# A change to a kernel

A Trainium2 kernel in raw Bass. Each change is traced through the code before it is run; then its result is given, and at the end why.

## The inputs

From the reference program:

~~~python
kernel_name = 'mk_macaron_d1_jaxref_r2_e80290'
_drawn_inputs = setup_inputs
def setup_inputs(seed: int=0):
    np.random.seed(seed)
    _w = jnp.asarray
    def _L0_attn_setup():
        import jax, jax.numpy as jnp
        import numpy as np
        N_HEAD = 16
        EPS = 1e-06
        def _linear_attention(q, k, v):
            B, H, D = (q.shape[1], q.shape[2], q.shape[3])
            def step(carry, qkv_t):
                S, z = carry
                qt, kt, vt = qkv_t
                S = S + kt[..., :, None] * vt[..., None, :]
                z = z + kt
                num = jnp.einsum('bhi,bhij->bhj', qt, S)
                den = jnp.sum(qt * z, axis=-1, keepdims=True)
                return ((S, z), num / (den + EPS))
            S0 = jnp.zeros((B, H, D, D), q.dtype)
            z0 = jnp.zeros((B, H, D), q.dtype)
            _, y = jax.lax.scan(step, (S0, z0), (q, k, v))
            return y
        key = jax.random.key(seed)
        k1, k2, k3 = jax.random.split(key, 3)
        B, T, C = (2, 1024, 512)
        x = jax.random.normal(k1, (B, T, C), dtype=jnp.float32)
        w_attn = jax.random.normal(k2, (C, 3 * C), dtype=jnp.float32) * 0.02
        w_proj = jax.random.normal(k3, (C, C), dtype=jnp.float32) * 0.02
        return {'x': x, 'w_attn': w_attn, 'w_proj': w_proj}
    _L0_attn_in = _L0_attn_setup()
    def _L0_ffn_setup():
        import jax, jax.numpy as jnp
        import numpy as np
        D_MODEL = 512
        M = 64
        INNER = 16
        key = jax.random.key(seed)
        ks = jax.random.split(key, 9)
        def init(k, shape, fan_in):
            bound = 1.0 / np.sqrt(fan_in)
            return jax.random.uniform(k, shape, jnp.float32, -bound, bound)
        x = jax.random.normal(ks[0], (16, 2048, D_MODEL), dtype=jnp.float32)
        Win = init(ks[1], (D_MODEL, M), D_MODEL)
        bin_ = init(ks[2], (M,), D_MODEL)
        W1 = init(ks[3], (M, INNER), 1)
        b1 = init(ks[4], (M, INNER), 1)
        W2 = init(ks[5], (M, INNER), INNER)
        b2 = init(ks[6], (M,), INNER)
        Wout = init(ks[7], (M, D_MODEL), M)
        bout = init(ks[8], (D_MODEL,), M)
        return {'x': x, 'Win': Win, 'bin_': bin_, 'W1': W1, 'b1': b1, 'W2': W2, 'b2': b2, 'Wout': Wout, 'bout': bout}
    _L0_ffn_in = _L0_ffn_setup()
    _d = {'L0_attn_x': _L0_attn_in['x'], 'L0_attn_w_attn': _L0_attn_in['w_attn'], 'L0_attn_w_proj': _L0_attn_in['w_proj'], 'L0_ffn_Win': _L0_ffn_in['Win'], 'L0_ffn_bin_': _L0_ffn_in['bin_'], 'L0_ffn_W1': _L0_ffn_in['W1'], 'L0_ffn_b1': _L0_ffn_in['b1'], 'L0_ffn_W2': _L0_ffn_in['W2'], 'L0_ffn_b2': _L0_ffn_in['b2'], 'L0_ffn_Wout': _L0_ffn_in['Wout'], 'L0_ffn_bout': _L0_ffn_in['bout']}
    _x0 = _d['L0_attn_x']
    _d['L0_attn_x'] = jax.random.normal(jax.random.fold_in(jax.random.key(seed), 1), (16, 1024, 512), dtype=_x0.dtype)
    del _x0
    return _d
def setup_inputs(seed=0):
    import zlib
    import numpy as np
    out = dict(_drawn_inputs(seed))
    spreads = {}
    factors = {'L0_ffn_bin_': 8.0}
    for name, (base, spread) in spreads.items():
        noise = np.random.default_rng([zlib.crc32(name.encode()), seed]).standard_normal(out[name].shape)
        drawn = base * np.exp(spread * noise) if base else spread * noise
        out[name] = jnp.asarray(drawn.astype(out[name].dtype))
    for name, factor in factors.items():
        out[name] = (out[name] * factor).astype(out[name].dtype)
    return out
~~~

## The kernel

This version passes the check below. Parts that the changes do not touch are left out, as marked.

~~~python
from contextlib import ExitStack
import concourse.bass as bass
from concourse import mybir
F32 = mybir.dt.float32
F32R = mybir.dt.float32r
ALU = mybir.AluOpType
ACT = mybir.ActivationFunctionType
P = 128
TILES = 4
BLK = P * TILES
SLOTS = 5
D = 32
# ... lines 13 to 15 left out
HB = BLK // 2
LN_EPS, EPS = 1e-5, 1e-6
L1, L3, L2 = 0, 1, 2
QPOS = {0: 1, 1: 2, 3: 3, 2: 4}
class Waits:
    def __init__(self, eng):
        self.eng, self.passed = eng, {}
    def wait_ge(self, sem, value):
        if value > self.passed.get(id(sem), 0):
            self.passed[id(sem)] = value
            self.eng.wait_ge(sem, value)
def f32(ap):
    return ap.bitcast(F32)
def macaron_kernel(nc, x, w_attn, w_proj, Win, bin_, W1, b1, W2, b2, Wout, bout, out):
    B, T, C = x.shape
    NB = B * T // BLK
    PER = T // BLK
    assert C == 512 and W1.shape == (M, INNER) and T == 2 * BLK
    xv = x.rearrange("b t c -> (b t) c").rearrange("(k q p) c -> k p q c", q=TILES, p=P)
    ov = out.rearrange("b t c -> (b t) c").rearrange("(k q p) c -> k p q c", q=TILES, p=P)
    ctx = ExitStack()
    with ctx:
        def sb(name, shape, dt=F32):
            return ctx.enter_context(nc.sbuf_tensor(name, shape, dt))
        def sem(name):
            return ctx.enter_context(nc.semaphore(name))
        wa_h, wa_l = sb("wa_h", [P, KC, 3 * C], F32R), sb("wa_l", [P, KC, 3 * C], F32R)
        wp_h, wp_l = sb("wp_h", [P, KC, C], F32R), sb("wp_l", [P, KC, C], F32R)
# ... lines 44 to 51 stand in the diff
        res = [sb(f"res{i}", [P, TILES, C]) for i in range(SLOTS)]
        xhat = [sb(f"xhat{i}", [P, C]) for i in range(4)]
        xh, xl = sb("xh", [P, KC, BLK], F32R), sb("xl", [P, KC, BLK], F32R)
        qT, kT = sb("qT", [P, 4, BLK]), sb("kT", [P, 4, BLK])
        v = sb("v", [P, TILES, C])
        A = sb("A", [P, 4, 4, P])
        ktok = [sb(f"ktok{i}", [P, C]) for i in range(2)]
        S = sb("S", [P, 4, P])
        yh = [sb(f"yh{i}", [P, 4, P], F32R) for i in range(2)]
        yl = [sb(f"yl{i}", [P, 4, P], F32R) for i in range(2)]
        ffs, fft = sb("ffs", [P, 2, HB]), sb("fft", [P, HB])
# ... lines 63 to 83 stand in the diff
        s_ch, s_yhf, s_ylf, s_fi, s_ft, s_fs, s_bias, s_fo, s_fadd = (
            [sem(f"s_{n}{i}") for i in range(2)]
            for n in ("ch", "yhf", "ylf", "fi", "ft", "fs", "bias", "fo", "fadd"))
# ... lines 87 to 94 stand in the diff
        s_qS, s_num, s_yh, s_yl, s_up, s_S, s_po, s_x2 = (
            sem(f"s_{n}") for n in ("qS", "num", "yh", "yl", "up", "S", "po", "x2"))
        def mid(j):
            return 0 <= j < NB
# ... lines 99 to 104 left out
        def nth_read(b, t):
            return 7 * (b // PER) + TILES * (b % PER) + t
        def nth_update(b, t):
            return 7 * (b // PER) + TILES * (b % PER) + t + 1
        def updates(b, t):
            return not (b % PER == PER - 1 and t == TILES - 1)
# ... lines 111 to 116 left out
        EARLY, LATE = (0, 1, 2, 3, 5, 6, 7), (5, 6, 7)
        def emptied(kind, b, i):
            if kind == "bout":
                return s_hbout, 1
            if kind in ("q", "k"):
                return s_elu[kind == "k"], 4 * b + (QPOS[i] if kind == "q" else i + 1)
            if kind in ("c0", "c1"):
                return s_ylf[kind == "c1"], 4 * b + i + 1
            if kind in ("o0", "o1"):
# ... lines 126 to 132 stand in the diff
                k = ring[n % len(ring)]
                spot[kind, b, i] = k, came.get(k)
                came[k] = emptied(kind, b, i)
        give(EARLY, [("bout", 0, 0)] + [("c1", 0, c) for c in range(4)] + [("c1", 1, c) for c in range(4)]
             + [("o1", 0, t) for t in range(4)] + [("xT", 0, t) for t in range(4)] + [("o1", 1, t) for t in range(4)])
        before_scores = {}
        for j in range(NB + 2):
            def there(*products):
                return [(kind, b, i) for kind, b, i in products
                        if 0 <= b < NB and not (kind in ("c1", "o1") and b < 2) and not (kind == "xT" and b == 0)
# ... lines 143 to 153 stand in the diff
                             ("o1", f, 2), ("o1", f, 3)))
            if mid(j):
# ... lines 156 to 162 stand in the diff
        ALL_SMALL = 16 * 10
        block = ctx.enter_context(nc.Block())
        @block.sync
        def _(eng):
# ... lines 167 to 174 left out
            eng.dma_start(wo_st[0:M, :], Wout).then_inc(s_wo, 16)
            eng.dma_start(wo_st[M:P, :], Wout).then_inc(s_wo, 16)
            load(1)
            for dst, src in ((w1c, W1), (b1c, b1), (w2c, W2)):
                for h in range(2):
                    eng.dma_start(dst[M * h:M * h + M, :], src).then_inc(s_small, 16)
# ... lines 181 to 187 stand in the diff
            eng.dma_start(wp_st, w_proj.rearrange("(k p) n -> p k n", p=P)).then_inc(s_wp, 16)
            load(2)
            load(3)
            load(4)
            for b in range(NB):
                e.wait_ge(s_fadd[0], 4 * b + TILES)
# ... lines 194 to 198 left out
                e.wait_ge(s_st[b % SLOTS], 16 * (b // SLOTS + 1))
        @block.gpsimd
        def _(eng):
# ... lines 202 to 210 stand in the diff
                              base=0, pattern=[[-1, P]], channel_multiplier=1).then_inc(s_const, 1)
# ... lines 212 to 220 stand in the diff
                eng.tensor_scalar(nmr[:, n, :], mv[:, n, :, 1], LN_EPS, None, ALU.add).then_inc(s_ve[n], 1)
                e.wait_ge(s_ve[n], b + 1)
                eng.tensor_tensor(rstd[:, n, :], nmr[:, n, :], mhalf[:, :], ALU.pow).then_inc(s_pw[n], 1)
            def weights_lo(n):
                if n == "p":
                    e.wait_ge(s_whi, 6)
                    eng.tensor_tensor(wp_l[:, :, :], wp_st, f32(wp_h[:, :, :]), ALU.subtract).then_inc(s_walo, 1)
                else:
                    w = slice(n * C, n * C + C)
                    e.wait_ge(s_whi, 2 + WALO[n])
                    eng.tensor_tensor(wa_l[:, :, w], wa_st[n][:, :, :], f32(wa_h[:, :, w]), ALU.subtract).then_inc(s_walo, 1)
            def bias(half, b, t):
                n = L1 if half else L3
                e.wait_ge(s_xn[n], 4 * b + TILES)
                e.wait_ge(s_hbout, 1)
# ... lines 236 to 255 stand in the diff
                eng.tensor_tensor(A[:, h, :, :], A[:, h, :, :], tri[:, :].unsqueeze(1).to_broadcast([P, 4, P]),
                                  ALU.mult).then_inc(s_am[h], 1)
            rstds(L1, 0)
            rstds(L1, 1)
            for b in range(2):
                for t in range(TILES):
                    bias(1, b, t)
            weights_lo(1)
            weights_lo(0)
            rstds(L2, 0)
            weights_lo(2)
# ... lines 267 to 291 stand in the diff
                    bias(1, j + 2, 0)
                if mid(j):
                    mask(j, 1, 0)
                    mask(j, 1, 2)
                    mask(j, 2, 0)
                if last(j):
                    bias(0, j - 1, 0)
# ... lines 299 to 302 left out
                if last(j):
                    bias(0, j - 1, 1)
                    bias(0, j - 1, 2)
                if pre(j):
                    bias(1, j + 2, 1)
                if last(j):
                    bias(0, j - 1, 3)
                if pre(j):
                    bias(1, j + 2, 2)
                    bias(1, j + 2, 3)
# ... lines 313 to 317 left out
        def _(eng):
            e = Waits(eng)
            def copy(dst, src, done):
                eng.activation(dst, src, ACT.Copy).then_inc(done, 1)
            def normalise(n, b, t):
# ... lines 323 to 335 left out
                eng.activation(xhat[t][:, :], res[b % SLOTS][:, t, :], ACT.Identity,
                               bias=nmr[:, n, t:t + 1], scale=rstd[:, n, t:t + 1]).then_inc(s_xn[n], 1)
            def chunk(half, b, c):
# ... lines 339 to 349 left out
                copy(yh[o][:, :, :], bank[spot[f"c{half}", b, c][0]][:, :].rearrange("p (g t) -> p g t", g=4), s_yhf[half])
            def ff_shift(half, b):
# ... lines 352 to 355 left out
                for s in range(2):
                    here, there_ = slice(M * s, M * s + M), slice(M - M * s, 2 * M - M * s)
                    w = slice(HB * s, HB * s + HB)
                    eng.activation(fft[here, :], bank[NUM][there_, w], ACT.Identity,
                                   bias=binc[there_, 0:1]).then_inc(s_ft[half], 1)
            def hidden(j, i, lo, hi):
# ... lines 362 to 367 left out
                eng.activation(ffr[i % 2][:, lo:hi, :], ffs[:, lo:hi, :], ACT.Relu,
                               bias=b1c[:, i:i + 1], scale=w1c[:, i:i + 1]).then_inc(s_hr, 1)
            def gates(j, lo, hi):
                for s in range(2):
                    here = slice(M * s, M * s + M)
# ... lines 373 to 375 left out
                    copy(gate[here, lo:hi, s, :], acc[here, lo:hi, :], s_gh)
            def channels(b, t):
                e.wait_ge(s_xT, 4 * b + t + 1)
                e.wait_ge(s_pv, 4 * b)
                src = bank[spot["xT", b, t][0]][:, :].rearrange("p (c t) -> p c t", c=KC)
                copy(xh[:, :, t * P:t * P + P], src, s_xTh)
            def project(b, which, g):
                dst = (qT, kT)[which]
                k = spot["qk"[which], b, g][0]
                n = 4 * b + (g + 1 if which else QPOS[g])
                e.wait_ge(s_p[which], n)
                e.wait_ge(s_walo, WALO[which])
                e.wait_ge(s_kt, 4 * b)
# ... lines 389 to 402 stand in the diff
                if b:
                    if updates(b - 1, t):
                        e.wait_ge(s_up, nth_update(b - 1, t))
                    else:
                        e.wait_ge(s_num, 4 * (b - 1) + t + 1)
                copy(v[:, t, :], bank[spot["v", b, t][0]][:, :], s_v)
            def key(b, t):
# ... lines 410 to 413 left out
                copy(ktok[t % 2][:, :], bank[spot["key", b, t][0]][:, :], s_ktok)
            def score(b, t, h):
                e.wait_ge(s_num, 4 * b + t)
                e.wait_ge(s_walo, 4)
                e.wait_ge(s_sc[h], 4 * b + t + 1)
                copy(A[:, h, :, :], bank[h][:, :].rearrange("p (g i) -> p g i", g=4), s_ac[h // 2])
            def ysplit(b, t):
# ... lines 421 to 423 left out
                    e.wait_ge(s_po, 4 * b + t - 1)
                else:
                    e.wait_ge(s_fi[0], 4 * (b - 1) + t + 3)
# ... lines 427 to 434 stand in the diff
            copy(wo_h[:, :], wo_st, s_whi)
            e.wait_ge(s_mbout, 1)
            eng.activation(hbout[:, :], bank[spot["bout", 0, 0][0]][:, :], ACT.Copy, scale=0.5).then_inc(s_hbout, 1)
            for b in range(2):
                for t in range(TILES):
# ... lines 440 to 445 left out
                for s in range(2):
                    here, there_ = slice(M * s, M * s + M), slice(M - M * s, 2 * M - M * s)
                    w = slice(HB * s, HB * s + HB)
                    eng.activation(fft[here, :], bank[NUM][there_, w], ACT.Identity,
                                   bias=binc[there_, 0:1]).then_inc(s_ft[1], 1)
            e.wait_ge(s_wa[1], 16)
            copy(wa_h[:, :, C:2 * C], wa_st[1][:, :, :], s_whi)
            e.wait_ge(s_fs[1], 4)
            for i in range(INNER):
                e.wait_ge(s_hm, i - 1)
                eng.activation(ffr[i % 2][:, :, :], ffs[:, :, :], ACT.Relu,
                               bias=b1c[:, i:i + 1], scale=w1c[:, i:i + 1]).then_inc(s_hr, 1)
            for s in range(2):
                here = slice(M * s, M * s + M)
                e.wait_ge(s_hm, INNER)
                copy(gate[here, :, s, :], acc[here, :, :], s_gh)
            e.wait_ge(s_wa[0], 16)
            copy(wa_h[:, :, 0:C], wa_st[0][:, :, :], s_whi)
            for t in range(TILES):
                normalise(L2, 0, t)
            for t in range(TILES):
                channels(0, t)
            e.wait_ge(s_wa[2], 16)
            copy(wa_h[:, :, 2 * C:], wa_st[2][:, :, :], s_whi)
            e.wait_ge(s_wp, 16)
            copy(wp_h[:, :, :], wp_st, s_whi)
            for j in range(NB + 2):
# ... lines 473 to 486 left out
                    normalise(L3, j - 1, 3)
                if mid(j):
                    project(j, 1, 0)
# ... lines 490 to 497 stand in the diff
                    project(j, 1, 2)
# ... lines 499 to 514 stand in the diff
                    ff_shift(0, j - 1)
                if pre(j):
                    normalise(L1, j + 2, 2)
# ... lines 518 to 539 stand in the diff
                    normalise(L2, j + 1, 0)
                    normalise(L2, j + 1, 1)
                hid_all(0, 1, 2)
# ... lines 543 to 557 left out
                if mid(j):
                    score(j, 1, 0)
                    key(j, 2)
# ... lines 561 to 586 left out
                if mid(j):
                    ysplit(j, 3)
                    key(j, 3)
        @block.vector
        def _(eng):
            e = Waits(eng)
            def stats(n, b, t):
# ... lines 594 to 600 left out
                if t == TILES - 1:
                    e.wait_ge(s_pw[n], b + 1)
                    e.wait_ge(s_ag[n], 4 * b + TILES)
                    eng.scalar_tensor_tensor(nmr[:, n, :], mv[:, n, :, 0], -1.0, rstd[:, n, :],
                                             ALU.mult, ALU.mult).then_inc(s_nmr[n], 1)
            def stats_of_sum(n, b, t):
                e.wait_ge(s_x2 if n == L3 else s_fadd[1], 4 * b + t + 1)
                stats(n, b, t)
            def lo_part(dst, src, hi, done):
                eng.tensor_tensor(dst, src, f32(hi), ALU.subtract).then_inc(done, 1)
            def chunk(half, b, c):
# ... lines 612 to 615 left out
                lo_part(yl[o][:, :, :], bank[spot[f"c{half}", b, c][0]][:, :].rearrange("p (g t) -> p g t", g=4),
                        yh[o][:, :, :], s_ylf[half])
            def ff_add(half, b):
                e.wait_ge(s_ft[half], 2 * b + 2)
                for s in range(2):
                    here, w = slice(M * s, M * s + M), slice(HB * s, HB * s + HB)
# ... lines 622 to 625 left out
                    eng.tensor_tensor(ffs[here, 1 if half == 1 and b != 0 else 0, :], bank[NUM][here, w], fft[here, :],
                                      ALU.add).then_inc(s_fs[half], 1)
            def hidden(j, i, lo, hi):
                r = ffr[i % 2]
                e.wait_ge(s_hr, hid(j, i))
                if i == 0:
                    e.wait_ge(s_small, ALL_SMALL)
                    e.wait_ge(s_gl, gat(j - 1, 1))
                    eng.tensor_scalar(acc[:, lo:hi, :], r[:, lo:hi, :], w2c[:, 0:1], b2c[:, 0:1],
                                      ALU.mult, ALU.add).then_inc(s_hm, 1)
                else:
                    e.wait_ge(s_hm, hid(j, i) - 1)
                    eng.scalar_tensor_tensor(acc[:, lo:hi, :], r[:, lo:hi, :], w2c[:, i:i + 1], acc[:, lo:hi, :],
                                             ALU.mult, ALU.add).then_inc(s_hm, 1)
            def gates(j, lo, hi):
                for s in range(2):
                    here, there_ = slice(M * s, M * s + M), slice(M - M * s, 2 * M - M * s)
# ... lines 643 to 645 left out
            def ff_out(half, b, t):
# ... lines 647 to 649 left out
                eng.scalar_tensor_tensor(r[:, t, :], bank[spot[f"o{half}", b, t][0]][:, :], 0.5, r[:, t, :],
                                         ALU.mult, ALU.add).then_inc(s_fadd[half], 1)
            def channels(b, t):
                e.wait_ge(s_xTh, 4 * b + t + 1)
                w = slice(t * P, t * P + P)
                lo_part(xl[:, :, w], bank[spot["xT", b, t][0]][:, :].rearrange("p (c t) -> p c t", c=KC),
                        xh[:, :, w], s_xTl)
            def project(b, which, g):
                dst = (qT, kT)[which]
                n = 4 * b + (g + 1 if which else QPOS[g])
                e.wait_ge(s_exp[which], n)
                eng.scalar_tensor_tensor(dst[:, g, :], bank[spot["qk"[which], b, g][0]][:, :], 0.0, dst[:, g, :],
                                         ALU.max, ALU.add).then_inc(s_elu[which], 1)
# ... lines 663 to 679 stand in the diff
                e.wait_ge(s_walo, 4)
                e.wait_ge(s_sc[h], 4 * b + t + 1)
                eng.tensor_tensor(A[:, h, :, :], bank[h][:, :].rearrange("p (g i) -> p g i", g=4),
                                  tri[:, :].unsqueeze(1).to_broadcast([P, 4, P]), ALU.mult).then_inc(s_am[h], 1)
            def ysplit(b, t):
                o = t % 2
                e.wait_ge(s_yh, 4 * b + t + 1)
                lo_part(yl[o][:, :, :], bank[NUM][:, :].rearrange("p (g i) -> p g i", g=4), yh[o][:, :, :], s_yl)
            def update(b, t):
                src = bank[spot["up", b, t][0]][:, 0:P].rearrange("p (g n) -> p g n", g=4)
                e.wait_ge(s_up, nth_update(b, t))
                e.wait_ge(s_const, 4)
                e.wait_ge(s_qS, nth_read(b, t))
                e.wait_ge(s_S, nth_update(b, t) - 1)
                for h in range(4):
                    d = slice(D * h, D * h + D)
                    if reads_none(b, t):
                        op = eng.tensor_copy(S[d, :, d], src[d, :, :])
                    else:
                        op = eng.tensor_tensor(S[d, :, d], src[d, :, :], S[d, :, d], ALU.add)
                    if h == 3:
                        op.then_inc(s_S, 1)
            def outer(b, t):
                r = res[b % SLOTS]
                e.wait_ge(s_po, 4 * b + t + 1)
                eng.tensor_tensor(r[:, t, :], bank[spot["y", b, t][0]][:, :], r[:, t, :], ALU.add).then_inc(s_x2, 1)
                stats_of_sum(L3, b, t)
            e.wait_ge(s_whi, 1)
            lo_part(win[:, :, M:P], win_st, win[:, :, 0:M], s_wlo)
            e.wait_ge(s_whi, 2)
            lo_part(wo_l[:, :], wo_st, wo_h[:, :], s_wlo)
            for t in range(TILES):
                stats(L1, 0, t)
            for b in range(2):
                if b == 0:
                    for t in range(TILES):
# ... lines 716 to 722 left out
            for b in range(2):
                for t in range(TILES):
                    ff_out(1, b, t)
                    stats_of_sum(L2, b, t)
                if b == 0:
                    for t in range(TILES):
                        channels(0, t)
            for j in range(NB + 2):
# ... lines 731 to 745 left out
                if mid(j):
                    zsum(j, 0)
# ... lines 748 to 754 left out
                if mid(j):
                    project(j, 1, 2)
                    zsum(j, 1)
# ... lines 758 to 773 stand in the diff
                    project(j, 1, 3)
                    zsum(j, 3)
                if pre(j):
# ... lines 777 to 790 stand in the diff
                    ff_out(0, j - 2, 2)
                hid_all(0, 1, 2)
# ... lines 793 to 860 left out
        def _(eng):
            e = Waits(eng)
            def take(kind, b, i):
                k, ready = spot[kind, b, i]
                if ready:
                    e.wait_ge(*ready)
                return bank[k]
            def split3(o, pairs, first=True, final=True):
                n = 3 * len(pairs)
                i = 0
                for lh, ll, rh, rl in pairs:
                    for l, r in ((lh, rh), (lh, rl), (ll, rh)):
                        i += 1
                        op = eng.matmul(o, l, r, start=first and i == 1, stop=final and i == n)
                return op
            def chunk(half, b, c):
                n = L1 if half else L3
                o = take(f"c{half}", b, c)
                e.wait_ge(s_const, 7)
                for t in range(TILES):
                    e.wait_ge(s_xn[n], 4 * b + t + 1)
                    op = eng.transpose(o[:, t * P:t * P + P], xhat[t][:, c * P:c * P + P], ident[:, :])
                op.then_inc(s_ch[half], 1)
            def ff_in(half, b, c):
# ... lines 885 to 895 left out
                e.wait_ge(s_wlo, 1)
                e.wait_ge(s_ylf[half], 4 * b + c + 1)
                eng.matmul(bank[NUM][:, :], win[:, c, :], yh[o][:, :, :].rearrange("p g t -> p (g t)"),
                           start=c == 0, stop=False)
                eng.matmul(bank[NUM][:, :], win[:, c, :], yl[o][:, :, :].rearrange("p g t -> p (g t)"),
                           start=False, stop=c == KC - 1).then_inc(s_fi[half], 1)
            def ff_out(half, b, t, of):
                o = take(f"o{half}", b, t)
                e.wait_ge(s_gl, gat(of, 1))
                e.wait_ge(s_wlo, 2)
                s, w = t // 2, slice(t % 2 * P, t % 2 * P + P)
# ... lines 907 to 909 left out
            def channels(b, t):
                o = take("xT", b, t)
                e.wait_ge(s_xn[L2], 4 * b + t + 1)
                e.wait_ge(s_const, 7)
                for c in range(KC):
                    op = eng.transpose(o[:, c * P:c * P + P], xhat[t][:, c * P:c * P + P], ident[:, :])
                op.then_inc(s_xT, 1)
            def project(b, which, g):
                o = take("qk"[which], b, g)
                col = which * C + g * P
                e.wait_ge(s_walo, WALO[which])
# ... lines 921 to 932 stand in the diff
                e.wait_ge(s_walo, WALO[2])
                op = split3(o[:, :], [(xh[:, c, w], xl[:, c, w], wa_h[:, c, 2 * C:], wa_l[:, c, 2 * C:])
                                      for c in (2 * part, 2 * part + 1)], part == 0, part == 1)
                if part:
                    op.then_inc(s_pv, 1)
            def key(b, t):
                o = take("key", b, t)
                e.wait_ge(s_elu[1], 4 * b + 4)
                e.wait_ge(s_const, 7)
                w = slice(t * P, t * P + P)
                for g in range(4):
                    op = eng.transpose(o[:, g * P:g * P + P], kT[:, g, w], ident[:, :])
                op.then_inc(s_kt, 1)
            def scores(b, t, part):
                w = slice(t * P, t * P + P)
                heads = (0, 1) if part < 2 else (2, 3)
                if part % 2 == 0:
                    for h in heads:
                        if t == 0:
                            if before_scores[b][h]:
# ... lines 953 to 959 stand in the diff
                        op = eng.matmul(bank[h][:, g * P:g * P + P], kT[d, g, w], qT[d, g, w], start=True, stop=True)
                        if g == 3:
                            op.then_inc(s_sc[h], 1)
            def attend(b, t):
                w = slice(t * P, t * P + P)
                num = bank[NUM]
                first = reads_none(b, t)
# ... lines 967 to 972 left out
                if not first:
                    pb, pt = (b, t - 1) if t else (b - 1, TILES - 1)
                    e.wait_ge(s_S, nth_update(pb, pt))
                    for g in range(4):
                        op = eng.matmul(num[:, g * P:g * P + P], S[:, g, :], qT[:, g, w], start=g == 0, stop=False,
# ... lines 978 to 981 left out
                e.wait_ge(s_v, 4 * b + t + 1)
                for g in range(4):
                    for h in range(4):
                        d = slice(D * h, D * h + D)
                        op = eng.matmul(num[d, g * P:g * P + P], v[:, t, (4 * g + h) * D:(4 * g + h + 1) * D], A[:, h, g, :],
                                        start=first and g == 0, stop=True, skip_group_check=True)
                op.then_inc(s_num, 1)
            def update(b, t):
                o = take("up", b, t)
                e.wait_ge(s_ktok, 4 * b + t + 1)
                e.wait_ge(s_v, 4 * b + t + 1)
                for g in range(4):
                    for h in range(4):
                        d, n = slice(D * h, D * h + D), slice(g * P + D * h, g * P + D * h + D)
                        op = eng.matmul(o[d, g * D:g * D + D], ktok[t % 2][:, n], v[:, t, n], start=True, stop=True)
                op.then_inc(s_up, 1)
            def outer(b, t, part):
                o = take("y", b, t) if part == 0 else bank[spot["y", b, t][0]]
                i = t % 2
                e.wait_ge(s_yl, 4 * b + t + 1)
                e.wait_ge(s_walo, 4)
                op = split3(o[:, :], [(yh[i][:, g, :], yl[i][:, g, :], wp_h[:, g, :], wp_l[:, g, :])
                                      for g in (2 * part, 2 * part + 1)], part == 0, part == 1)
# ... lines 1005 to 1013 stand in the diff
                    if c:
                        ff_in(1, b, c - 1)
                ff_in(1, b, KC - 1)
            for b in range(2):
                for t in range(TILES):
                    ff_out(1, b, t, -1)
                if b == 0:
                    for t in range(TILES):
                        channels(0, t)
            for j in range(NB + 2):
                is_mid, is_last, is_pre, is_nxt = mid(j), last(j), pre(j), nxt(j)
                if is_mid:
# ... lines 1026 to 1032 left out
                if is_mid:
                    project(j, 1, 2)
                    project(j, 0, 3)
                if is_last:
# ... lines 1037 to 1049 stand in the diff
                if is_mid:
                    project(j, 1, 3)
                    values(j, 0, 0)
                if is_pre:
                    chunk(1, j + 2, 0)
                    chunk(1, j + 2, 1)
# ... lines 1056 to 1078 stand in the diff
                if is_mid:
                    scores(j, 0, 0)
                    values(j, 2, 1)
                    scores(j, 0, 3)
                    scores(j, 0, 1)
# ... lines 1084 to 1086 left out
                if is_mid:
                    scores(j, 1, 2)
                    scores(j, 1, 0)
                if is_nxt:
                    channels(j + 1, 1)
                if is_mid:
                    attend(j, 0)
                    update(j, 0)
                    scores(j, 1, 1)
                    key(j, 2)
                    scores(j, 1, 3)
# ... lines 1098 to 1101 left out
                if is_mid:
                    scores(j, 2, 0)
                    scores(j, 2, 1)
                    attend(j, 1)
                    update(j, 1)
                    scores(j, 2, 2)
                    outer(j, 0, 0)
                    scores(j, 2, 3)
                    scores(j, 3, 0)
                    scores(j, 3, 1)
                    outer(j, 0, 1)
                    scores(j, 3, 2)
                    attend(j, 2)
                    update(j, 2)
                    scores(j, 3, 3)
# ... lines 1117 to 1120 left out
                if is_mid:
# ... lines 1122 to 1124 left out
                    key(j, 3)
# ... lines 1126 to 1130 left out
                if is_mid and updates(j, 3):
# ... lines 1132 to 1134 left out
                if is_mid:
# ... lines 1136 to 1143 left out
def kernel(**inputs):
# ... lines 1145 to 1150 left out
    for name in _INS:
        a = _np.ascontiguousarray(inputs[name])
        arrays[f"in_{name}_dram"] = a
        args.append(nc.dram_tensor(f"in_{name}_dram", a.shape, _mybir.dt.from_np(a.dtype), kind="ExternalInput").ap())
# ... lines 1155 to 1160 left out
~~~

## The check

Each version is built for the chip and then run in the instruction-level simulator with its race detector on. The run must end, and the outputs must be finite and agree with the reference within bounds. A version can fail by a data race, a semaphore race, a deadlock, NaN or inf, wrong values, a read of memory that it has not written, or a refusal by the build. The simulator fills memory that was never written with NaN and refuses most reads of bytes that still belong to an earlier tile.

## Change 1, to the kernel above

~~~diff
--- before.py
+++ after.py
@@ -44,8 +44,8 @@
         win = sb("win", [P, KC, P], F32R)
         wo_h, wo_l = sb("wo_h", [P, C], F32R), sb("wo_l", [P, C], F32R)
         hbout = sb("hbout", [P, C])
-        ident, tri, bones = sb("ident", [P, P]), sb("tri", [P, P]), sb("bones", [P, P])
-        ones = sb("ones", [1, P])
+        ident, tri = sb("ident", [P, P]), sb("tri", [P, P])
+        heads_of, chans_of = sb("heads_of", [P, 4, D]), sb("chans_of", [P, 4, P])
         w1c, b1c, w2c = sb("w1c", [P, INNER]), sb("b1c", [P, INNER]), sb("w2c", [P, INNER])
         binc, b2c = sb("binc", [P, 1]), sb("b2c", [P, 1])
         mhalf = sb("mhalf", [P, TILES])
@@ -63,21 +63,20 @@
         ffr = [sb(f"ffr{i}", [P, 2, HB]) for i in range(2)]
         acc = sb("acc", [P, 2, HB])
         gate = sb("gate", [P, 2, 2, HB], F32R)
-        z2 = sb("z2", [P, 2, BLK])
+        z4 = sb("z4", [P, 4, BLK])
+        rden = sb("rden", [P, P])
         zc = sb("zc", [P, 4])
         st = sb("st", [P, 3, TILES, 6])
         mv = sb("mv", [P, 3, TILES, 2])
         rstd = sb("rstd", [P, 3, TILES])
         nmr = sb("nmr", [P, 3, TILES])
-        zh, zl = sb("zh", [P, BLK], F32R), sb("zl", [P, BLK], F32R)
-        bones_r = sb("bones_r", [P, P], F32R)
         bank = [ctx.enter_context(nc.psum_tensor(f"bank{i}", [P, 512], F32)) for i in range(8)]
         NUM = 4
         s_ld = [sem(f"s_ld{i}") for i in range(SLOTS)]
         s_st = [sem(f"s_st{i}") for i in range(SLOTS)]
         s_win, s_wo, s_small, s_bout, s_wp = (sem(f"s_{n}") for n in ("win", "wo", "small", "bout", "wp"))
         s_wa = [sem(f"s_wa{n}") for n in range(3)]
-        s_const, s_bones, s_whi, s_wlo, s_walo = (sem(f"s_{n}") for n in ("const", "bones", "whi", "wlo", "walo"))
+        s_const, s_whi, s_wlo, s_walo = (sem(f"s_{n}") for n in ("const", "whi", "wlo", "walo"))
         s_mbout, s_hbout = sem("s_mbout"), sem("s_hbout")
         s_bn, s_ag, s_ve, s_pw, s_nmr, s_xn = ([sem(f"s_{n}{i}") for i in range(3)]
                                                for n in ("bn", "ag", "ve", "pw", "nmr", "xn"))
@@ -87,8 +86,8 @@
         s_hr, s_hm, s_gh, s_gl = (sem(f"s_{n}") for n in ("hr", "hm", "gh", "gl"))
         s_xT, s_xTh, s_xTl = (sem(f"s_{n}") for n in ("xT", "xTh", "xTl"))
         s_p, s_relu, s_exp, s_elu = ([sem(f"s_{n}{i}") for i in range(2)] for n in ("p", "relu", "exp", "elu"))
-        s_scan, s_zc, s_zq, s_zh, s_zl, s_den, s_rd, s_rec, s_qn = (
-            sem(f"s_{n}") for n in ("scan", "zc", "zq", "zh", "zl", "den", "rd", "rec", "qn"))
+        s_scan, s_zc, s_zq, s_den, s_rd, s_rec, s_rb, s_qn = (
+            sem(f"s_{n}") for n in ("scan", "zc", "zq", "den", "rd", "rec", "rb", "qn"))
         s_pv, s_v, s_kt, s_ktok = (sem(f"s_{n}") for n in ("pv", "v", "kt", "ktok"))
         s_sc, s_am = ([sem(f"s_{n}{i}") for i in range(4)] for n in ("sc", "am"))
         s_ac = [sem(f"s_ac{i}") for i in range(2)]
@@ -126,7 +125,9 @@
                 return s_fadd[kind == "o1"], 4 * b + i + 1
             if kind == "up":
                 return s_S, nth_update(b, i)
-            return {"den": s_rd, "v": s_v, "key": s_ktok, "xT": s_xTl, "y": s_x2}[kind], 4 * b + i + 1
+            if kind == "den":
+                return s_rd, b + 1
+            return {"rb": s_qn, "v": s_v, "key": s_ktok, "xT": s_xTl, "y": s_x2}[kind], 4 * b + i + 1
         spot, came = {}, {}
         def give(ring, products):
             for n, (kind, b, i) in enumerate(products):
@@ -143,11 +144,12 @@
                         and not (kind == "up" and not updates(b, i))]
             a, n, f = j - 1, j + 1, j + 2
             give(EARLY, there(("q", j, 0), ("q", j, 1), ("k", j, 0), ("k", j, 1), ("c0", a, 0), ("c0", a, 1), ("k", j, 2),
-                              ("q", j, 3), ("c0", a, 2), ("den", j, 0), ("c0", a, 3), ("q", j, 2), ("den", j, 1),
-                              ("k", j, 3), ("v", j, 0), ("c1", f, 0), ("c1", f, 1), ("v", j, 1), ("den", j, 2),
-                              ("key", j, 0), ("c1", f, 2), ("c1", f, 3)))
+                              ("q", j, 3), ("c0", a, 2), ("c0", a, 3), ("q", j, 2),
+                              ("k", j, 3), ("v", j, 0), ("c1", f, 0), ("c1", f, 1), ("v", j, 1), ("key", j, 0),
+                              ("den", j, 0), ("c1", f, 2), ("c1", f, 3)))
+            give((0, 1, 2, 3), there(("rb", j, 0), ("rb", j, 1), ("rb", j, 2), ("rb", j, 3)))
             before_scores[j] = [came.get(h) for h in range(4)]
-            give(LATE, there(("key", j, 1), ("den", j, 3), ("v", j, 2), ("v", j, 3), ("o0", j - 2, 2), ("xT", n, 0),
+            give(LATE, there(("key", j, 1), ("v", j, 2), ("v", j, 3), ("o0", j - 2, 2), ("xT", n, 0),
                              ("xT", n, 1), ("up", j, 0), ("key", j, 2), ("o0", j - 2, 3), ("xT", n, 2), ("up", j, 1),
                              ("y", j, 0), ("up", j, 1 + 1), ("y", j, 1), ("xT", n, 3), ("y", j, 2), ("key", j, 3),
                              ("o0", a, 0), ("o0", a, 1), ("o1", f, 0), ("up", j, 3), ("o1", f, 1), ("y", j, 3),
@@ -156,7 +158,7 @@
                 for h in range(4):
                     came[h] = s_am[h] if h % 2 else s_ac[h // 2], 4 * j + TILES
         win_st = ffr[0][:, 0, :].rearrange("p (k m) -> p k m", k=KC)
-        wo_st = z2[:, 0, :]
+        wo_st = z4[:, 0, :]
         wa_st = [qT, kT, v]
         wp_st = A[:, :, :, :].rearrange("p h g n -> p h (g n)")
         WALO = {1: 1, 0: 2, 2: 3}
@@ -181,7 +183,7 @@
             for h in range(2):
                 eng.dma_start(binc[M * h:M * h + M, :], bin_.rearrange("(m a) -> m a", a=1)).then_inc(s_small, 16)
                 eng.dma_start(b2c[M * h:M * h + M, :], b2.rearrange("(m a) -> m a", a=1)).then_inc(s_small, 16)
-            eng.dma_start(z2[0:1, 1, :], bout.rearrange("(a n) -> a n", a=1)).then_inc(s_bout, 16)
+            eng.dma_start(z4[0:1, 1, :], bout.rearrange("(a n) -> a n", a=1)).then_inc(s_bout, 16)
             wa_v = w_attn.rearrange("(k p) n -> p k n", p=P)
             for n in (1, 0, 2):
                 eng.dma_start(wa_st[n][:, :, :], wa_v[:, :, n * C:n * C + C]).then_inc(s_wa[n], 16)
@@ -202,9 +204,8 @@
             e = Waits(eng)
             eng.memset(ident[:, :], 0.0).then_inc(s_const, 1)
             eng.memset(tri[:, :], 1.0).then_inc(s_const, 1)
-            eng.memset(bones[:, :], 0.0).then_inc(s_const, 1)
+            eng.memset(heads_of[:, :, :], 0.0).then_inc(s_const, 1)
             eng.memset(S[:, :, :], 0.0).then_inc(s_const, 1)
-            eng.memset(ones[:, :], 1.0).then_inc(s_const, 1)
             eng.memset(mhalf[:, :], -0.5).then_inc(s_const, 1)
             e.wait_ge(s_const, 1)
             eng.affine_select(out=ident[:, :], in_=ident[:, :], compare_op=ALU.not_equal, fill=1.0,
@@ -212,9 +213,17 @@
             e.wait_ge(s_const, 2)
             eng.affine_select(out=tri[:, :], in_=tri[:, :], compare_op=ALU.is_ge, fill=0.0,
                               base=0, pattern=[[1, P]], channel_multiplier=-1).then_inc(s_const, 1)
-            for h in range(4):
-                e.wait_ge(s_const, 8 + h)
-                eng.memset(bones[D * h:D * h + D, D * h:D * h + D], 1.0).then_inc(s_const, 1)
+            eng.memset(chans_of[:, :, :], 0.0).then_inc(s_const, 1)
+            for g in range(4):
+                for h in range(4):
+                    e.wait_ge(s_const, 8 + 4 * g + h)
+                    eng.memset(heads_of[D * h:D * h + D, g, 4 * g + h:4 * g + h + 1], 1.0).then_inc(s_const, 1)
+            for t in range(TILES):
+                e.wait_ge(s_const, 24 + t)
+                eng.affine_select(out=chans_of[:, :, :].rearrange("p g (h d) -> p g h d", h=4),
+                                  in_=chans_of[:, :, :].rearrange("p g (h d) -> p g h d", h=4),
+                                  compare_op=ALU.not_equal, fill=1.0, base=-D * t,
+                                  pattern=[[-4, 4], [-1, 4], [0, D]], channel_multiplier=1).then_inc(s_const, 1)
             def rstds(n, b):
                 e.wait_ge(s_ag[n], 4 * b + TILES)
                 e.wait_ge(s_xn[n], 4 * b)
@@ -236,20 +245,12 @@
                 r = res[b % SLOTS]
                 eng.tensor_tensor(r[:, t, :], r[:, t, :], hbout[:, :], ALU.add).then_inc(s_bias[half], 1)
             def zsum(b, g):
-                z = z2[:, g % 2, :]
+                z = z4[:, g, :]
                 e.wait_ge(s_scan, 4 * b + g + 1)
                 e.wait_ge(s_elu[0], 4 * b + QPOS[g])
                 eng.tensor_copy(zc[:, g:g + 1], z[:, BLK - 1:BLK]).then_inc(s_zc, 1)
                 e.wait_ge(s_zc, 4 * b + g + 1)
                 eng.tensor_tensor(z, qT[:, g, :], z, ALU.mult).then_inc(s_zq, 1)
-            def zsplit(b, g):
-                e.wait_ge(s_zh, 4 * b + g + 1)
-                e.wait_ge(s_den, 4 * b + g)
-                eng.tensor_tensor(zl[:, :], z2[:, g % 2, :], f32(zh[:, :]), ALU.subtract).then_inc(s_zl, 1)
-            def qnorm(b, g, half):
-                w = slice(half * HB, half * HB + HB)
-                e.wait_ge(s_rec, 8 * b + 2 * g + half + 1)
-                eng.tensor_tensor(qT[:, g, w], qT[:, g, w], z2[:, g % 2, w], ALU.mult).then_inc(s_qn, 1)
             def mask(b, t, h):
                 e.wait_ge(s_const, 8)
                 e.wait_ge(s_ac[h // 2], 4 * b + t + 1)
@@ -267,25 +268,14 @@
             rstds(L2, 1)
             weights_lo("p")
             for j in range(NB + 2):
+                if mid(j):
+                    zsum(j, 0)
                 if pre(j):
                     rstds(L1, j + 2)
                 if mid(j):
-                    zsum(j, 0)
                     zsum(j, 1)
-                    zsplit(j, 0)
-                    zsplit(j, 1)
-                    qnorm(j, 0, 0)
-                    qnorm(j, 0, 1)
-                    qnorm(j, 1, 0)
                     zsum(j, 2)
-                    qnorm(j, 1, 1)
-                    zsplit(j, 2)
                     zsum(j, 3)
-                    qnorm(j, 2, 0)
-                    qnorm(j, 2, 1)
-                    zsplit(j, 3)
-                    qnorm(j, 3, 0)
-                    qnorm(j, 3, 1)
                     mask(j, 0, 2)
                     mask(j, 0, 0)
                 if pre(j):
@@ -389,14 +379,6 @@
                 eng.activation(dst[:, g, :], bank[k][:, :], ACT.Relu, scale=-1.0).then_inc(s_relu[which], 1)
                 e.wait_ge(s_relu[which], n)
                 eng.activation(dst[:, g, :], dst[:, g, :], ACT.Exp, scale=-1.0).then_inc(s_exp[which], 1)
-            def zsplit(b, g):
-                e.wait_ge(s_zq, 4 * b + g + 1)
-                e.wait_ge(s_den, 4 * b + g)
-                copy(zh[:, :], z2[:, g % 2, :], s_zh)
-            def den(b, g):
-                e.wait_ge(s_den, 4 * b + g + 1)
-                e.wait_ge(s_zl, 4 * b + g + 1)
-                eng.activation(z2[:, g % 2, :], bank[spot["den", b, g][0]][:, :], ACT.Identity, bias=EPS).then_inc(s_rd, 1)
             def values(b, t):
                 e.wait_ge(s_pv, 4 * b + t + 1)
                 e.wait_ge(s_walo, WALO[2])
@@ -427,8 +409,6 @@
                     e.wait_ge(s_fi[1], min(4 * (b + 2) + t + 3, 4 * NB))
                     e.wait_ge(s_po, 4 * b)
                 copy(yh[o][:, :, :], bank[NUM][:, :].rearrange("p (g i) -> p g i", g=4), s_yh)
-            e.wait_ge(s_const, 12)
-            copy(bones_r[:, :], bones[:, :], s_bones)
             e.wait_ge(s_win, 16)
             copy(win[:, :, 0:M], win_st, s_whi)
             e.wait_ge(s_wo, 32)
@@ -490,8 +470,6 @@
                     project(j, 1, 1)
                 if last(j):
                     chunk(0, j - 1, 0)
-                if mid(j):
-                    zsplit(j, 0)
                 if last(j):
                     chunk(0, j - 1, 1)
                 if mid(j):
@@ -499,16 +477,12 @@
                     project(j, 0, 3)
                 if last(j):
                     chunk(0, j - 1, 2)
-                if mid(j):
-                    den(j, 0)
-                    zsplit(j, 1)
                 if last(j):
                     chunk(0, j - 1, 3)
                 if pre(j):
                     normalise(L1, j + 2, 0)
                 if mid(j):
                     project(j, 0, 2)
-                    den(j, 1)
                 if pre(j):
                     normalise(L1, j + 2, 1)
                 if last(j):
@@ -518,22 +492,18 @@
                     normalise(L1, j + 2, 3)
                 if mid(j):
                     project(j, 1, 3)
-                    zsplit(j, 2)
                 if pre(j):
                     chunk(1, j + 2, 0)
                     chunk(1, j + 2, 1)
                 if mid(j):
                     values(j, 0)
-                    den(j, 2)
                     key(j, 0)
-                    zsplit(j, 3)
                     values(j, 1)
                 if pre(j):
                     chunk(1, j + 2, 2)
                     chunk(1, j + 2, 3)
                 if mid(j):
                     key(j, 1)
-                    den(j, 3)
                 if pre(j):
                     ff_shift(1, j + 2)
                 if nxt(j):
@@ -663,17 +633,24 @@
             def zsum(b, g):
                 first = b % PER == 0
                 e.wait_ge(s_elu[1], 4 * b + g + 1)
-                e.wait_ge(s_qn, 8 * b + 2 * (g - 2) + 2)
+                e.wait_ge(s_den, b)
                 e.wait_ge(s_wlo, 2)
                 e.wait_ge(s_mbout, 1)
                 if not first:
                     e.wait_ge(s_zc, 4 * (b - 1) + g + 1)
-                eng.tensor_tensor_scan(z2[:, g % 2, :], kT[:, g, :], kT[:, g, :], 0.0 if first else zc[:, g:g + 1],
+                eng.tensor_tensor_scan(z4[:, g, :], kT[:, g, :], kT[:, g, :], 0.0 if first else zc[:, g:g + 1],
                                        ALU.add, ALU.bypass).then_inc(s_scan, 1)
-            def rec(b, g, half):
-                w = slice(half * HB, half * HB + HB)
-                e.wait_ge(s_rd, 4 * b + g + 1)
-                eng.reciprocal(z2[:, g % 2, w], z2[:, g % 2, w]).then_inc(s_rec, 1)
+            def rec(b):
+                e.wait_ge(s_den, b + 1)
+                e.wait_ge(s_rb, b)
+                eng.tensor_scalar(rden[:, :], bank[spot["den", b, 0][0]][:, 0:P], EPS, None, ALU.add).then_inc(s_rd, 1)
+                e.wait_ge(s_rd, b + 1)
+                eng.reciprocal(rden[:, :], rden[:, :]).then_inc(s_rec, 1)
+            def qnorm(b, t):
+                w = slice(t * P, t * P + P)
+                e.wait_ge(s_rb, b + 1)
+                eng.tensor_tensor(qT[:, :, w], bank[t][:, :].rearrange("p (g i) -> p g i", g=4), qT[:, :, w],
+                                  ALU.mult).then_inc(s_qn, 1)
             def mask(b, t, h):
                 e.wait_ge(s_const, 8)
                 e.wait_ge(s_num, 4 * b + t)
@@ -758,16 +735,11 @@
                     project(j, 0, 3)
                 if last(j):
                     chunk(0, j - 1, 2)
-                if mid(j):
-                    rec(j, 0, 0)
                 if last(j):
                     chunk(0, j - 1, 3)
                 if mid(j):
-                    rec(j, 0, 1)
                     project(j, 0, 2)
-                    rec(j, 1, 0)
                     zsum(j, 2)
-                    rec(j, 1, 1)
                 if last(j):
                     ff_add(0, j - 1)
                 if mid(j):
@@ -777,14 +749,13 @@
                     chunk(1, j + 2, 0)
                     chunk(1, j + 2, 1)
                 if mid(j):
-                    rec(j, 2, 0)
-                    rec(j, 2, 1)
+                    rec(j)
                 if pre(j):
                     chunk(1, j + 2, 2)
                     chunk(1, j + 2, 3)
                 if mid(j):
-                    rec(j, 3, 0)
-                    rec(j, 3, 1)
+                    for t in range(TILES):
+                        qnorm(j, t)
                 if pre(j):
                     ff_add(1, j + 2)
                 if 0 <= j - 2 < NB:
@@ -921,12 +892,25 @@
                 e.wait_ge(s_xTl, 4 * b + TILES)
                 split3(o[:, :], [(wa_h[:, c, col:col + P], wa_l[:, c, col:col + P], xh[:, c, :], xl[:, c, :])
                                  for c in range(KC)]).then_inc(s_p[which], 1)
-            def den(b, g):
-                o = take("den", b, g)
-                e.wait_ge(s_zl, 4 * b + g + 1)
-                e.wait_ge(s_bones, 1)
-                eng.matmul(o[:, :], bones_r[:, :], zh[:, :], start=True, stop=False)
-                eng.matmul(o[:, :], bones_r[:, :], zl[:, :], start=False, stop=True).then_inc(s_den, 1)
+            def den(b):
+                o = take("den", b, 0)
+                e.wait_ge(s_const, 24)
+                for g in range(4):
+                    e.wait_ge(s_zq, 4 * b + g + 1)
+                    for t in range(TILES):
+                        op = eng.matmul(o[D * t:D * t + D, 0:P], heads_of[:, g, :], z4[:, g, t * P:t * P + P],
+                                        start=g == 0, stop=g == 3)
+                op.then_inc(s_den, 1)
+            def spread(b):
+                for g in range(4):
+                    take("rb", b, g)
+                e.wait_ge(s_rec, b + 1)
+                e.wait_ge(s_const, 28)
+                for g in range(4):
+                    for t in range(TILES):
+                        d = slice(D * t, D * t + D)
+                        op = eng.matmul(bank[t][:, g * P:g * P + P], chans_of[d, g, :], rden[d, :], start=True, stop=True)
+                op.then_inc(s_rb, 1)
             def values(b, t, part):
                 o = take("v", b, t) if part == 0 else bank[spot["v", b, t][0]]
                 w = slice(t * P, t * P + P)
@@ -953,7 +937,7 @@
                                 e.wait_ge(*before_scores[b][h])
                         else:
                             e.wait_ge(s_am[h] if h % 2 else s_ac[h // 2], 4 * b + t)
-                e.wait_ge(s_qn, 8 * b + 4 * (part % 2) + 4)
+                e.wait_ge(s_qn, 4 * b + t + 1)
                 for g in ((0, 1), (2, 3))[part % 2]:
                     for h in heads:
                         d = slice(D * h, D * h + D)
@@ -1005,9 +989,9 @@
                 if part:
                     op.then_inc(s_po, 1)
             e.wait_ge(s_bout, 16)
-            e.wait_ge(s_const, 5)
+            e.wait_ge(s_const, 7)
             o = take("bout", 0, 0)
-            eng.matmul(o[:, :], ones[0:1, :], z2[0:1, 1, :], start=True, stop=True).then_inc(s_mbout, 1)
+            eng.matmul(o[:, :], tri[0:1, :], z4[0:1, 1, :], start=True, stop=True).then_inc(s_mbout, 1)
             for b in range(2):
                 for c in range(KC):
                     chunk(1, b, c)
@@ -1037,13 +1021,10 @@
                     ff_in(0, j - 1, 0)
                     chunk(0, j - 1, 2)
                     ff_in(0, j - 1, 1)
-                if is_mid:
-                    den(j, 0)
                 if is_last:
                     chunk(0, j - 1, 3)
                 if is_mid:
                     project(j, 0, 2)
-                    den(j, 1)
                 if is_last:
                     ff_in(0, j - 1, 2)
                     ff_in(0, j - 1, 3)
@@ -1056,23 +1037,23 @@
                 if is_mid:
                     values(j, 0, 1)
                     values(j, 1, 0)
-                    den(j, 2)
                     key(j, 0)
                     values(j, 1, 1)
+                    den(j)
                 if is_pre:
                     ff_in(1, j + 2, 0)
                     ff_in(1, j + 2, 1)
                     chunk(1, j + 2, 2)
                     chunk(1, j + 2, 3)
                 if is_mid:
-                    scores(j, 0, 2)
+                    spread(j)
                     key(j, 1)
-                    den(j, 3)
                 if is_pre:
                     ff_in(1, j + 2, 2)
                     ff_in(1, j + 2, 3)
                 if is_mid:
                     values(j, 2, 0)
+                    scores(j, 0, 2)
                     values(j, 3, 0)
                 if 0 <= j - 2 < NB:
                     ff_out(0, j - 2, 2, j - 1)
~~~

### Trace

1. The hunks, in order.
- SBUF: `bones`, `ones`, `z2`, `zh`, `zl`, `bones_r` go; `heads_of` [P,4,32], `chans_of` [P,4,128], `z4` [P,4,512] and `rden` [P,128] come.
- Semaphores: `s_bones`, `s_zh`, `s_zl` go; `s_rb` comes; `s_den`, `s_rd`, `s_rec` count per block, `s_qn` four per block.
- Ring: one `den` per block, `rb` on banks 0 to 3, `den,3` out of LATE.
- Staging of `Wout` and `bout` moves to `z4`.
- GpSimd: new constants, `zsum` on `z4[:, g]`, `zsplit`/`qnorm` gone, `zsum(j,0)` ahead of `rstds(L1, j+2)`.
- ScalarE: `zsplit`, `den`, `bones_r` gone.
- VectorE: `zsum` waits `s_den`; new `rec`, `qnorm`.
- TensorE: new `den`, `spread`; `scores` waits `s_qn` at 4b+t+1; `scores(j,0,2)` later; the `bout` matmul uses `tri`.

2. Space, with KC=4, M=64, INNER=16. wa 49152 + wp 16384 + win 2048 + wo 4096 + hbout 2048 = 73728. ident and tri 1024, heads_of 512, chans_of 2048: 77312. Small columns 192+8+16: 77528. res 40960, xhat 8192, xh/xl 16384, qT/kT 16384, v 8192, A 8192, ktok 4096, S 2048, yh/yl 8192: 190168. ffs, fft, ffr, acc, gate 2048+1024+4096+2048+4096: 203480. z4 8192, rden 512: 212184. zc, st, mv, rstd, nmr 16+288+96+48+48: 212680. The Trainium skill on SBUF gives about 208 KiB, 212992 bytes. Padding small tensors to 32 bytes gives 212800. It fits by a hair; the allocator's granularity and any reserved constants stay unseen.

3. Do the old `s_const` numbers still name the right writes? New order: ident 1, tri 2, heads_of 3, S 4, mhalf 5, ident select 6, tri select 7, chans_of 8, sixteen memsets 9 to 24, four selects 25 to 28. Transposes wait 7 (ident is 6); `mask` waits 8 (tri is 7); `update` waits 4 (S is 4). GpSimd itself has waited to 27 before `rstds`, covering mhalf. The `bout` matmul waits 7, and `tri` keeps 1 where i-p>=0, so row 0 is all ones. Closed.

4. Constant contents. `heads_of[D*h.., g, 4*g+h]` is 1 on partitions of head h, and the first memset waits 8, past the zero fill. The select on `chans_of` tests p-32t-4g-h != 0, so partition 32t+4g+h gets ones over columns 32h..32h+31; each of the four selects waits for the one before (24+t). The view [P,4,4,32] agrees with the pattern counts 4, 4, 32. TensorE waits 24 before `heads_of` and 28 before `chans_of`.

5. `den`. Output `o[D*t:D*t+D, 0:P]` sums over g, giving row 32t+4g+h = the denominator of head 4g+h at token 128t+i. Four groups are open at once in one bank: does a start at t=1 clear t=0's bits? The Trainium skill on PSUM puts the zero region at bank times written quadrant, and each t is its own quadrant with M=32. No clearing. Columns 16 to 31 of `heads_of` are zero, so rows 16..31 hold 0, not unwritten bytes. A group check keyed coarser than the quadrant is not visible.

6. `rec`. It waits `s_den` b+1 and `s_rb` b, so the earlier `spread` has finished reading `rden`. EPS is added, `s_rd` awaited, then the reciprocal runs. Unused rows become 1e6, finite, and meet zero rows of `chans_of`: p-32t never exceeds 15 in a one. One PSUM input only. Closed.

7. `spread`. K=32 at partitions 32t into `bank[t]`: row tile t always owns bank t, so two row tiles do not share a bank. Each matmul starts and stops alone on its own columns, so clearing bits loses no data. `s_rb` sits on the last matmul; matmuls complete in program order. `qnorm` then gets bank[t][32h+d, g, i] = 1/den of head 4g+h, matching the layout of `qT[:, g, w]`.

8. Rings, middle trip: q0 0, q1 1, k0 2, k1 3, c00 5, c01 6, k2 7, q3 0, c02 1, c03 2, q2 3, k3 5, v0 6, c1f0 7, c1f1 0, v1 1, key0 2, den 3, c1f2 5, c1f3 6. `rb` then waits c1f1 (`s_ylf[1]`), v1, key0, den (`s_rd`). TensorE issues in that order. Trip 0 has no c0: k2 5, q3 6, q2 7, k3 0, v0 1, c1f0 2, c1f1 3, v1 5, key0 6, den 7, c1f2 0, c1f3 1. Here `spread` waits on the last two c1 chunks. Does VectorE reach them? It runs `rec(j)`, then `chunk(1, j+2, 2)` and `3`, then `qnorm`; TensorE has issued both chunks and `ff_in` 0 and 1 before `spread`. No cycle. Trips 30 and 31 lack c1: v1 7, key0 0, den 1; `rb` waits key0, den, c03, q2, all earlier. LATE starts key1 5, v2 6, v3 7, in TensorE's order, with `spread` ahead of key1.

9. `scores` on banks 0 to 3. `before_scores` is taken after `rb`, so bank h waits `s_qn` 4b+h+1, after VectorE has read it. Tile t waits `s_qn` 4b+t+1, which covers all four g. `attend` follows those scores on TensorE, so its read of `qT` is covered too.

10. `z4` reuse. The scan for block b waits `s_den` b, hence all of `den(b-1)`, which waited every `s_zq`, which follows each `zc` copy. `wo_st` in slot 0 and `bout` in slot 1 are guarded by `s_wlo` 2 and `s_mbout` 1. `qnorm` overwrites `qT` after `s_rb`, behind `s_den`, behind GpSimd's reads. Closed.

11. `zsum(j,0)` before `rstds(L1, j+2)` on GpSimd. The last `stats(L1, ...)` on VectorE waits `s_pw`, which `rstds` supplies, while `zsum(j,0)` on GpSimd waits `s_scan` 4j+1 from VectorE's `zsum(j,0)`. If that stats call stood before VectorE's `zsum(j,0)`, the two would lock. Those VectorE lines are left out on both sides of `zsum(j,0)`, so the order cannot be settled here. The later use, `normalise(L1, j+2, 0)` after `chunk(0, j-1, 3)`, permits stats after the scan.

12. Removed waits: no printed line still waits on `s_zh`, `s_zl`, `s_bones` or the eight-per-block `s_qn`. `s_rd`, `s_rb`, `s_rec` and `s_qn` each have one incrementing engine, so no wait can be met by rival increments.

13. Weighing: no printed line gives a certain fault. A lock from step 11 ranks first among the possible ones, then space, which fits by a hair, then a coarse group check. The riskiest new access is `spread` writing banks 0 to 3, closed by `take("rb", b, g)` together with `e.wait_ge(s_rec, b + 1)`. The forecast is a pass.

Verdict before the run: it passes the check (chance of passing: 77 in 100).

### Result

The version passed the check. It also gave the right result on a Trainium2 chip.

## Why change 1 passed

A near version failed with a data race:

~~~text
RaceCondition: Serialization hazard (Pool instruction with Q7 core 2 writing SBUF partitions 32-47 then Pool instruction with Q7 core 0 writing SBUF partitions 32-47): the earlier instruction is Pool instruction #13 and engine Pool is only synchronized with Pool instructions through #7 when the current instruction issues; two Q7 cores both reading, or both writing, the same 16 SBUF partitions at the same time can corrupt data and hang the Pool engine (seen on trn2 hardware). Make the Pool engine wait for the earlier instruction's completion before it issues the current one.
Earlier instruction:
[cut]
~~~

From that version to this one (the hunks that bear on the fault; 4 others are left out):

~~~diff
--- before.py
+++ after.py
@@ -215,10 +215,10 @@
                               base=0, pattern=[[1, P]], channel_multiplier=-1).then_inc(s_const, 1)
             eng.memset(chans_of[:, :, :], 0.0).then_inc(s_const, 1)
-            e.wait_ge(s_const, 3)
             for g in range(4):
                 for h in range(4):
+                    e.wait_ge(s_const, 8 + 4 * g + h)
                     eng.memset(heads_of[D * h:D * h + D, g, 4 * g + h:4 * g + h + 1], 1.0).then_inc(s_const, 1)
             for t in range(TILES):
-                e.wait_ge(s_const, 8 if t == 0 else 23 + t)
+                e.wait_ge(s_const, 24 + t)
                 eng.affine_select(out=chans_of[:, :, :].rearrange("p g (h d) -> p g h d", h=4),
                                   in_=chans_of[:, :, :].rearrange("p g (h d) -> p g h d", h=4),
~~~

The place most likely to break is the constant set-up on GpSimd. The memsets of `heads_of[D * h:D * h + D, ...]` start at partition 0, 32, 64 or 96. For a start of 32, Q7 core 0 serves partitions 32-47, while in an operand starting at 0 core 2 serves them. The GPSIMD page says consecutive Pool instructions are no barrier between cores.

The line `e.wait_ge(s_const, 8 + 4 * g + h)` keeps this right. At g=0, h=0 it waits for 8, so everything through the `chans_of` fill has completed; each later memset waits for the one before it. The selects continue with `24 + t`.

The near version had one `e.wait_ge(s_const, 3)` ahead of all sixteen memsets. That covers only the `ident`, `tri` and `heads_of` fills. The message names core 2, then core 0, on partitions 32-47, with Pool synchronized only through #7 and the earlier one being #13. The pair is cut: likely a start-0 `tri` select or `chans_of` fill, then the h=1 memset. The message supplies the deciding rule: two cores writing the same 16 partitions at once can corrupt data and hang Pool, even when the bytes differ. The kernel before the change had `e.wait_ge(s_const, 8 + h)` in its `bones` loop.

The trace in hindsight. The forecast was right. Steps 5 to 9 closed the new matmul and bank traffic; step 7's "row tile t always owns bank t" matches the row-tile rule of the PSUM page. The trace missed one risk: steps 3 and 4 read the `s_const` waits as order on bytes and count values, never as order between Q7 cores on shared partitions. Step 2 rested on unseen allocator granularity, step 5 on a group check, step 11 on left-out lines. The pass settles that the kernel fits, builds and does not lock.

To carry over. When a change adds Pool instructions whose operands start at different partitions, check that each is held, by a wait or an explicit drain, until the completion of the earlier Pool instructions with which it would have two different Q7 cores both reading, or both writing, the same 16 partitions, even where they touch different tensors.
